# A change to a kernel

A Trainium2 kernel in Tile. Each change is traced through the code before it is run; then its result is given, and at the end why.

## The inputs

From the reference program:

~~~python
kernel_name = 'mk_perceiver_d1_seqx_r4_887c45'
~~~

The reference program's inputs, by name, type and shape:

~~~text
x: float32 [16, 64, 1024]
ctx_1024: float32 [16, 1601, 256]
mask_SxS2_ff0: float32 [64, 1601]
L0_attn_w_gate: float32 [2752, 1024]
L0_attn_w_up: float32 [2752, 1024]
L0_attn_w_down: float32 [1024, 2752]
L0_ffn_router_w: float32 [8, 1024]
L0_ffn_router_b: float32 [8]
L0_ffn_A: float32 [8, 16, 1024]
L0_ffn_Bm: float32 [8, 1024, 16]
~~~

## The kernel

This version passes the check below. Parts that the changes do not touch are left out, as marked.

~~~python
import math
from contextlib import ExitStack
import concourse.bass as bass
import concourse.tile as tile
from concourse import mybir
from concourse.masks import make_identity
# ... lines 7 to 14 stand in the diff
AX = mybir.AxisListType
PSUM = bass.MemoryType.PSUM
P = 128
B, S, D = 16, 64, 1024
T, C = 1601, 256
HD = 32
NT = B * S // P
NTC = (T + P - 1) // P
TL = T - (NTC - 1) * P
NCH = 4
CH = (T + NCH - 1) // NCH
I = 2752
IC = 344
# ... lines 28 to 34 stand in the diff
K_ZERO = I // 2
E, R = 8, 16
SCALING = 8.0 / R
EPS = 1e-5
LOWEST = -3.0e38
@with_exitstack
def tile_perceiver_layer(
    ctx: ExitStack,
    tc: tile.TileContext,
    x_in: bass.AP,
    ctx_v: bass.AP,
    ctx_t: bass.AP,
    mask: bass.AP,
# ... lines 48 to 54 stand in the diff
    out: bass.AP,
):
    nc = tc.nc
    const = ctx.enter_context(tc.tile_pool(name="const", bufs=1))
    resid = ctx.enter_context(tc.tile_pool(name="resid", bufs=1))
    small = ctx.enter_context(tc.tile_pool(name="small", bufs=4))
    ident = const.tile([P, P], F32, name="ident")
    make_identity(nc, ident)
    neg_half = const.tile([P, 1], F32, name="neg_half")
    nc.gpsimd.memset(neg_half, -0.5)
    x = [resid.tile([P, D], F32, tag=f"x{i}", name=f"x{i}") for i in range(NT)]
    class InOrder:
        def __init__(self, engine):
            self.engine = engine
        def __getattr__(self, op):
            def emit(*args, **kwargs):
# ... lines 71 to 76 stand in the diff
            nc.vector.bn_stats(st[:, j, :], xt[:, j * 512 : (j + 1) * 512])
        mv = small.tile([P, 2], F32, tag="mv", name=f"mv_{name}")
        nc.vector.bn_aggr(mv, st)
        ve = small.tile([P, 1], F32, tag="ve", name=f"ve_{name}")
        nc.vector.tensor_scalar(ve, mv[:, 1:2], EPS, None, ALU.add)
        rstd = small.tile([P, 1], F32, tag="rstd", name=f"rstd_{name}")
        nc.gpsimd.tensor_tensor(rstd, ve, neg_half, ALU.pow)
        if scale != 1.0:
            scaled = small.tile([P, 1], F32, tag="rsc", name=f"rsc_{name}")
# ... lines 86 to 100 stand in the diff
        tc.tile_pool(name="v", bufs=3) as vp,
        tc.tile_pool(name="qT", bufs=2) as qtp,
        tc.tile_pool(name="sc", bufs=2) as scp,
        tc.tile_pool(name="pT", bufs=8) as ptp,
        tc.tile_pool(name="oT", bufs=2) as otp,
        tc.tile_pool(name="ps_s", bufs=1, space=PSUM) as ps_s,
        tc.tile_pool(name="ps_t", bufs=3, space=PSUM) as ps_t,
        tc.tile_pool(name="ps_o", bufs=1, space=PSUM) as ps_o,
    ):
        mask2 = a1.tile([P, T], F32, name="mask2")
        qT, kv, oT, rs_tok = {}, {}, {}, {}
        def load_kv(b):
            kT = [ktp.tile([P, T], F32, tag="kT", name=f"kT{b}_{h}") for h in range(2)]
            for h in range(2):
                nc.sync.dma_start(kT[h], ctx_t[b, h * P : (h + 1) * P])
            v = [vp.tile([P, NTC, P], F32, tag="v", name=f"v{b}_{h}") for h in range(2)]
            full = (NTC - 1) * P
            for h in range(2):
                cols = ctx_v[b, :, h * P : (h + 1) * P]
                nc.sync.dma_start(
                    v[h][:, : NTC - 1, :], cols[:full].rearrange("(c p) d -> p c d", p=P)
                )
                nc.sync.dma_start(v[h][:TL, NTC - 1, :], cols[full:])
            kv[b] = kT, v
        def queries(i):
            mean, rstd = norm_stats(x[i], 1.0 / math.sqrt(HD), f"q{i}")
            xn = a1.tile([P, 2, 4, 4, HD], F32, tag="xn", name=f"xn{i}")
            xv = x[i].rearrange("p (h g r d) -> p h r g d", h=2, g=4, r=4)
            for h in range(2):
                dve.tensor_scalar(
                    xn[:, h], xv[:, h], mean, rstd, ALU.subtract, ALU.mult
                )
            return xn
        def turn_queries(i, xn):
            qt = qtp.tile([P, 2, 2, 4, S], F32, tag="qt", name=f"qt{i}")
            for h in range(2):
                pt = ps_t.tile([P, 4, P], F32, tag="pt", name=f"ptq{i}_{h}")
                for r in range(4):
                    pe.transpose(
                        pt[:, r, :], xn[:, h, r].rearrange("p g d -> p (g d)"), ident
                    )
                act.copy(
                    qt[:, h].rearrange("p b r s -> p r b s"),
                    pt.rearrange("p r (b s) -> p r b s", b=2),
                )
            qT[i] = qt
        class Group:
            def __init__(self, b, h, rh):
                self.b, self.h, self.rh = b, h, rh
                self.name = f"{b}_{h}_{rh}"
                self.sc, self.pT = {}, {}
            def scores(self, c):
                b, h, rh = self.b, self.h, self.rh
                if c == 0:
                    self.sc = [
                        scp.tile([P, T], F32, tag=f"sc{g}", name=f"sc{g}_{self.name}")
                        for g in range(4)
                    ]
                    self.mx = small.tile([P, 4, NCH], F32, tag="mx", name=f"mx_{self.name}")
                    self.sums = small.tile([P, 4], F32, tag="sums", name=f"sums_{self.name}")
                    if (h, rh) == (0, 1) and b + 1 < B:
                        load_kv(b + 1)
                t0, t1 = c * CH, min((c + 1) * CH, T)
                self.ps = [
                    ps_s.tile([P, CH], F32, tag=f"ps{g}", name=f"ps{g}_{self.name}_{c}")
                    for g in range(4)
                ]
                for g in range(4):
                    rows = slice(g * HD, (g + 1) * HD)
                    q = qT[b // 2][rows, h, b % 2, 2 * rh : 2 * rh + 2, :]
                    pe.matmul(
                        self.ps[g][:, : t1 - t0],
                        q.rearrange("p r s -> p (r s)"),
                        kv[b][0][h][rows, t0:t1],
# ... lines 175 to 177 left out
            def masked(self, c):
                t0, t1 = c * CH, min((c + 1) * CH, T)
                for g in range(4):
                    dve.tensor_tensor_reduce(
                        out=self.sc[g][:, t0:t1],
                        in0=self.ps[g][:, : t1 - t0],
                        in1=mask2[:, t0:t1],
                        scale=1.0,
                        scalar=LOWEST,
                        op0=ALU.add,
                        op1=ALU.max,
                        accum_out=self.mx[:, g, c : c + 1],
                    )
                if c == NCH - 1:
                    self.nm = small.tile([P, 4], F32, tag="nm", name=f"nm_{self.name}")
                    dve.tensor_reduce(self.nm, self.mx, AX.X, ALU.max, negate=True)
            def softmax(self, g):
                act.activation(
                    self.sc[g], self.sc[g], AF.Exp, bias=self.nm[:, g : g + 1], scale=1.0,
                    accum_out=self.sums[:, g : g + 1],
                )
            def turn(self, g):
                pT = ptp.tile([P, NTC, P], F32, tag="pT", name=f"pT{g}_{self.name}")
                self.pT[g] = pT
                copies = []
                for q in range(0, NTC, 4):
                    n = min(4, NTC - q)
                    pt = ps_t.tile([P, 4, P], F32, tag="pt", name=f"pt{g}_{self.name}_{q}")
                    for c in range(q, q + n):
                        w = min(P, T - c * P)
                        pe.transpose(
                            pt[:w, c - q, :], self.sc[g][:, c * P : c * P + w], ident
                        )
                    w = min(P, T - q * P)
                    copies.append((pT[:w, q : q + n, :], pt[:w, :n, :]))
                return copies
            def values(self, c0, c1):
                if c0 == 0:
                    self.po = ps_o.tile([P, P], F32, tag="po", name=f"po_{self.name}")
                po, v = self.po, kv[self.b][1][self.h]
                for c in range(c0, c1):
                    w = min(P, T - c * P)
                    for g in range(4):
                        pe.matmul(
                            po[g * HD : (g + 1) * HD, :],
                            v[:w, c, g * HD : (g + 1) * HD],
                            self.pT[g][:w, c, :],
                            start=(c == 0),
                            stop=(c == NTC - 1),
                        )
            def keep(self):
                i, bb = self.b // 2, self.b % 2
                if bb == 0 and self.h == 0 and self.rh == 0:
                    oT[i] = otp.tile([P, 2, 4, 2, S], F32, tag="oT", name=f"oT{i}")
                    rs_tok[i] = small.tile([P, 2, 4, 4], F32, tag="rs", name=f"rs{i}")
                act.copy(
                    oT[i][:, self.h, 2 * self.rh : 2 * self.rh + 2, bb, :],
                    self.po.rearrange("p (r s) -> p r s", r=2),
                )
                for rl in range(2):
                    dve.reciprocal(
                        rs_tok[i][bb * S : (bb + 1) * S, self.h, 2 * self.rh + rl, :],
                        self.sums[rl * S : (rl + 1) * S, :],
                    )
        def finish_tile(i):
            att = a1.tile([P, 2, 4, 4, HD], F32, tag="xn", name=f"att{i}")
            for h in range(2):
                pt = ps_t.tile([P, 4, P], F32, tag="pt", name=f"pto{i}_{h}")
                for r in range(4):
                    pe.transpose(
                        pt[:, r, :], oT[i][:, h, r].rearrange("p b s -> p (b s)"), ident
                    )
                dve.tensor_tensor(
                    att[:, h],
                    pt.rearrange("p r (g d) -> p r g d", g=4),
                    rs_tok[i][:, h].unsqueeze(3).to_broadcast([P, 4, 4, HD]),
                    ALU.mult,
                )
                xv = x[i].rearrange("p (h g r d) -> p h r g d", h=2, g=4, r=4)
                nc.gpsimd.tensor_tensor(xv[:, h], xv[:, h], att[:, h], ALU.add)
        nc.sync.dma_start(x[0], x_in[0:P])
        load_kv(0)
        for half in range(2):
            nc.scalar.dma_start(mask2[half * S : (half + 1) * S, :], mask)
        groups = [Group(b, h, rh) for b in range(B) for h in range(2) for rh in range(2)]
        ng = len(groups)
        quarters = [NTC * j // 4 for j in range(5)]
        turn_queries(0, queries(0))
        for c in range(NCH):
            groups[0].scores(c)
            groups[0].masked(c)
        groups[1].scores(0)
        groups[1].masked(0)
        groups[0].softmax(0)
        for n in range(ng + 1):
            new_tile = n + 2 < ng and (n + 2) % 8 == 0
            if n % 8 == 2 and n // 8 + 1 < NT:
                i = n // 8 + 1
                nc.sync.dma_start(x[i], x_in[i * P : (i + 1) * P])
            for g in range(4):
                if new_tile and g == 2:
                    turn_queries((n + 2) // 8, xn)
                part = None
                if g < 3 and n + 1 < ng:
                    part = groups[n + 1], g + 1
                elif g == 3 and n + 2 < ng:
                    part = groups[n + 2], 0
                if part:
                    part[0].scores(part[1])
                if n < ng:
                    if g < 3:
                        groups[n].softmax(g + 1)
                    copies = groups[n].turn(g)
                if part:
                    part[0].masked(part[1])
                if g == 3 and n + 1 < ng:
                    groups[n + 1].softmax(0)
                if n < ng:
                    for j, copy in enumerate(copies):
                        act.copy(*copy) if j < 2 else dve.tensor_copy(*copy)
                if new_tile and g == 0:
                    xn = queries((n + 2) // 8)
                if n > 0:
                    done = groups[n - 1]
                    done.values(quarters[g], quarters[g + 1])
                    if g == 3:
                        done.keep()
# ... lines 305 to 311 stand in the diff
        tc.tile_pool(name="s", bufs=6) as sp,
        tc.tile_pool(name="sel", bufs=1) as selp,
        tc.tile_pool(name="moe_w", bufs=1) as mw,
# ... lines 315 to 514 stand in the diff
    mask_SxS2_ff0,
    L0_attn_w_gate,
    L0_attn_w_up,
    L0_attn_w_down,
    L0_ffn_router_w,
    L0_ffn_router_b,
    L0_ffn_A,
    L0_ffn_Bm,
):
# ... lines 524 to 532 stand in the diff
    def wide(w):
        return np.asarray(w).reshape(NIC, IC, NH, P).transpose(0, 3, 2, 1)
    laid_out = {
        "x": np.asarray(x).reshape(B * S, D),
        "ctx_v": ctx_v,
        "ctx_t": ctx_v.transpose(0, 2, 1),
# ... lines 539 to 546 stand in the diff
    }
    nc = bacc.Bacc("TRN2", target_bir_lowering=False, num_devices=1)
    arrays, args = {}, []
    for name, a in laid_out.items():
        a = np.ascontiguousarray(a)
        arrays[f"in_{name}_dram"] = a
        dt = mybir.dt.from_np(a.dtype)
        args.append(nc.dram_tensor(f"in_{name}_dram", a.shape, dt, kind="ExternalInput").ap())
    args.append(nc.dram_tensor("out_0_dram", (B * S, D), F32, kind="ExternalOutput").ap())
    with tile.TileContext(nc) as tc:
        tile_perceiver_layer(tc, *args)
    r = run_bass_kernel_spmd(nc, [arrays], core_ids=[0])
    return np.asarray(r.results[0]["out_0_dram"]).reshape(B, S, D)
~~~

## The check

Each version is built for the chip and then run in the instruction-level simulator with its race detector on. The run must end, and the outputs must be finite and agree with the reference within bounds. A version can fail by a data race, a semaphore race, a deadlock, NaN or inf, wrong values, a read of memory that it has not written, or a refusal by the build. The simulator fills memory that was never written with NaN and refuses most reads of bytes that still belong to an earlier tile. Tile gives a tile its slot at its first write; tiles of one tag take their slots in the order in which the code first writes them, while other ready work may be reordered; a deadlock over slots is found when the kernel is built.

## Change 1, to the kernel above

~~~diff
--- before.py
+++ after.py
@@ -7,8 +7,8 @@
 from concourse._compat import with_exitstack
 F32 = mybir.dt.float32
 I32 = mybir.dt.int32
+BF16 = mybir.dt.bfloat16
 I16 = mybir.dt.int16
-I8 = mybir.dt.int8
 U8 = mybir.dt.uint8
 AF = mybir.ActivationFunctionType
 ALU = mybir.AluOpType
@@ -28,7 +28,6 @@
 NIC = I // IC
 NH = D // P
 NIB = (I + P - 1) // P
-IL = I - (NIB - 1) * P
 OC = 256
 NOC = D // OC
 assert I % 2 == 0
@@ -48,7 +47,6 @@
     wg: bass.AP,
     wu: bass.AP,
     wd: bass.AP,
-    wd_last: bass.AP,
     ra: bass.AP,
     router_b: bass.AP,
     bm: bass.AP,
@@ -71,6 +69,7 @@
                 return tc.keep_in_program_order(getattr(self.engine, op)(*args, **kwargs))
             return emit
     pe, dve, act = InOrder(nc.tensor), InOrder(nc.vector), InOrder(nc.scalar)
+    pool = InOrder(nc.gpsimd)
     def norm_stats(xt, scale, name):
         st = small.tile([P, 2, 6], F32, tag="st", name=f"st_{name}")
         for j in range(2):
@@ -86,15 +85,6 @@
             nc.vector.tensor_scalar(scaled, rstd, scale, None, ALU.mult)
             rstd = scaled
         return mv[:, 0:1], rstd
-    def normed_T(xt, xn, dst, pool, name):
-        mean, rstd = norm_stats(xt, 1.0, name)
-        nc.vector.tensor_scalar(xn, xt, mean, rstd, ALU.subtract, ALU.mult)
-        for g in range(2):
-            pt = pool.tile([P, 4, P], F32, tag="pt", name=f"pt_{name}_{g}")
-            for j in range(4):
-                c = 4 * g + j
-                nc.tensor.transpose(pt[:, j, :], xn[:, c * P : (c + 1) * P], ident)
-            nc.scalar.copy(dst[:, 4 * g : 4 * g + 4, :], pt)
     with (
         tc.tile_pool(name="a1", bufs=1) as a1,
         tc.tile_pool(name="kT", bufs=3) as ktp,
@@ -305,7 +295,6 @@
                 if g == 1 and n >= 9 and (n - 1) % 8 == 0:
                     finish_tile((n - 9) // 8)
         finish_tile(NT - 1)
-    pairs = [(i, i + 1) for i in range(0, NT, 2)]
     with (
         tc.tile_pool(name="ring", bufs=3) as ring,
         tc.tile_pool(name="hT", bufs=6) as htp,
@@ -315,200 +304,408 @@
         tc.tile_pool(name="moe", bufs=1) as mp,
         tc.tile_pool(name="route", bufs=4) as rp,
         tc.tile_pool(name="ps_g", bufs=3, space=PSUM) as ps_g,
-        tc.tile_pool(name="ps_x", bufs=2, space=PSUM) as ps_x,
-        tc.tile_pool(name="ps_d", bufs=3, space=PSUM) as ps_d,
+        tc.tile_pool(name="ps_x", bufs=3, space=PSUM) as ps_x,
+        tc.tile_pool(name="ps_d", bufs=2, space=PSUM) as ps_d,
     ):
-        s, hT = {}, {}
-        def normed(i):
-            s[i] = sp.tile([P, NIB * P], F32, tag="s", name=f"s{i}")
-            hT[i] = htp.tile([P, NH, P], F32, tag="hT", name=f"hT{i}")
-            normed_T(x[i], s[i][:, :D], hT[i], ps_x, f"f{i}")
-        def widen(w_dram, tiles, evacuate, name):
-            for c in range(NIC):
-                w = ring.tile([P, NH, IC], F32, tag="w", name=f"w_{name}_{c}")
-                nc.sync.dma_start(w, w_dram[c])
-                for i in tiles:
-                    pg = ps_g.tile([P, IC], F32, tag="pg", name=f"pg_{name}_{c}_{i}")
-                    for k in range(NH):
-                        nc.tensor.matmul(
-                            pg, hT[i][:, k, :], w[:, k, :],
-                            start=(k == 0), stop=(k == NH - 1),
-                        )
-                    evacuate(s[i][:, c * IC : (c + 1) * IC], pg)
-        def gate(tiles, name):
-            for i in tiles:
-                normed(i)
-            widen(wg, tiles, lambda st, pg: nc.scalar.activation(st, pg, AF.Silu), name)
-        def up(tiles, name):
-            widen(
-                wu, tiles,
-                lambda st, pg: nc.vector.tensor_tensor(st, pg, st, ALU.mult), name,
-            )
-        def drop_small(i0, i1):
-            pair = (i0, i1)
-            name = f"{i0}_{i1}"
-            si = [s[i][:, :I] for i in pair]
-            sg = [selp.tile([P, I], I8, tag=f"sg{n}", name=f"sg{i}") for n, i in enumerate(pair)]
-            eq = [selp.tile([P, I], U8, tag=f"eq{n}", name=f"eq{i}") for n, i in enumerate(pair)]
-            for n in range(2):
-                nc.scalar.activation(sg[n], si[n], AF.Sign)
-                nc.vector.tensor_scalar(
-                    si[n].bitcast(I32), si[n].bitcast(I32), 0x7FFFFFFF, None, ALU.bitwise_and
-                )
-            thr = small.tile([P, 2], F32, tag="thr", name=f"thr{name}")
-            nc.vector.memset(thr, 0.0)
-            for bit in range(30, -1, -1):
-                cand = small.tile([P, 2], F32, tag="cand", name=f"cand{name}_{bit}")
-                nc.vector.tensor_scalar(
-                    cand.bitcast(I32), thr.bitcast(I32), 1 << bit, None, ALU.bitwise_or
-                )
-                over = small.tile([P, 2], F32, tag="over", name=f"over{name}_{bit}")
-                nc.scalar.activation(
-                    eq[1], si[1], AF.Sign, bias=cand[:, 1:2], scale=-1.0,
-                    accum_out=over[:, 1:2],
-                )
-                nc.vector.tensor_scalar(
-                    eq[0], si[0], cand[:, 0:1], float(-K_ZERO), ALU.is_lt, ALU.add,
-                    accum_out=over[:, 0:1],
-                )
-                took = small.tile([P, 2], F32, tag="took", name=f"took{name}_{bit}")
-                nc.vector.scalar_tensor_tensor(took, over, 0.0, cand, ALU.is_lt, ALU.mult)
-                nc.vector.tensor_tensor(thr, thr, took, ALU.max)
-            short = small.tile([P, 1], F32, tag="short", name=f"short{name}")
-            nc.vector.tensor_scalar(
-                eq[1], si[1], thr[:, 1:2], float(-K_ZERO), ALU.is_le, ALU.add, accum_out=short
-            )
-            step = small.tile([P, 1], I32, tag="step", name=f"step{name}")
-            nc.vector.tensor_scalar(step, short, 0.0, None, ALU.is_lt)
-            thr1 = thr[:, 1:2].bitcast(I32)
-            nc.vector.tensor_tensor(thr1, thr1, step, ALU.add)
-            for n in range(2):
-                t = thr[:, n : n + 1]
-                above = small.tile([P, 1], F32, tag="above", name=f"above{name}_{n}")
-                nc.vector.tensor_scalar(
-                    eq[n], si[n], t, float(-K_ZERO), ALU.is_lt, ALU.add, accum_out=above
-                )
-                ties = small.tile([P, 1], F32, tag="ties", name=f"ties{name}_{n}")
-                nc.vector.tensor_scalar(ties, above, -1.0, None, ALU.mult)
-                nc.vector.tensor_scalar(eq[n], si[n], t, None, ALU.is_equal)
-                rank = selp.tile([P, I], I16, tag="rank", name=f"rank{name}_{n}")
-                nc.vector.tensor_tensor_scan(rank, eq[n], eq[n], 0.0, ALU.add, ALU.max)
-                nc.vector.scalar_tensor_tensor(eq[n], rank, ties, eq[n], ALU.is_gt, ALU.mult)
-                nc.vector.scalar_tensor_tensor(eq[n], si[n], t, eq[n], ALU.is_gt, ALU.add)
-                nc.vector.tensor_tensor(si[n], si[n], sg[n], ALU.mult)
-                nc.vector.tensor_tensor(si[n], si[n], eq[n], ALU.mult)
-        def turn(i):
-            for q in range(0, NIB, 4):
-                n = min(4, NIB - q)
-                pt = ps_x.tile([P, 4, P], F32, tag="pt", name=f"ptd_{i}_{q}")
-                for c in range(q, q + n):
-                    w = min(P, I - c * P)
-                    nc.tensor.transpose(
-                        pt[:w, c - q, :], s[i][:, c * P : c * P + w], ident
-                    )
-                m = n if q + n < NIB else n - 1
-                nc.scalar.copy(
-                    s[i][:, q * P : (q + m) * P], pt[:, :m, :].rearrange("p c t -> p (c t)")
-                )
-                if m < n:
-                    nc.scalar.copy(s[i][:IL, (q + m) * P : (q + n) * P], pt[:IL, m, :])
-        def down(tiles, name):
-            nb = NIB // 2
-            for o in range(NOC):
-                w = [
-                    ring.tile([P, nb, OC], F32, tag="w", name=f"w_{name}_{o}_{j}")
-                    for j in range(2)
-                ]
-                nc.sync.dma_start(w[0], wd[o, :, :nb, :])
-                nc.sync.dma_start(w[1][:, : NIB - 1 - nb, :], wd[o, :, nb:, :])
-                nc.sync.dma_start(w[1][:IL, NIB - 1 - nb, :], wd_last[o])
-                for i in tiles:
-                    pd = ps_d.tile([P, OC], F32, tag="pd", name=f"pd_{o}_{i}")
-                    for c in range(NIB):
-                        n = min(P, I - c * P)
-                        nc.tensor.matmul(
-                            pd, s[i][:n, c * P : (c + 1) * P], w[c // nb][:n, c % nb, :],
-                            start=(c == 0), stop=(c == NIB - 1),
-                        )
-                    xo = x[i][:, o * OC : (o + 1) * OC]
-                    nc.vector.tensor_tensor(xo, pd, xo, ALU.add)
         ra_sb = mw.tile([P, NH, E + E * R], F32, name="ra_sb")
         nc.scalar.dma_start(ra_sb, ra)
         bm_sb = mw.tile([E * R, D], F32, name="bm_sb")
         nc.scalar.dma_start(bm_sb, bm)
         rb_sb = mw.tile([P, E], F32, name="rb_sb")
         nc.scalar.dma_start(rb_sb, router_b.to_broadcast([P, E]))
-        def experts(i):
-            xn = mp.tile([P, D], F32, tag="xn", name=f"xn3_{i}")
-            h3T = mp.tile([P, NH, P], F32, tag="h3T", name=f"h3T_{i}")
-            normed_T(x[i], xn, h3T, ps_x, f"m{i}")
-            pl = ps_d.tile([P, E + E * R], F32, tag="pd", name=f"pl{i}")
-            for k in range(NH):
-                nc.tensor.matmul(
-                    pl, h3T[:, k, :], ra_sb[:, k, :], start=(k == 0), stop=(k == NH - 1)
-                )
+        plan = Plan({"pg": 3, "px": 3, "pd": 2})
+        add = plan.add
+        s, hT, a = {}, {}, {}
+        def transposed(src, dst, rank, name, after):
+            copies = []
+            for g in range(2):
+                box = {}
+                def turn(g=g, box=box):
+                    pt = ps_x.tile([P, 4, P], F32, tag="px", name=f"pt_{name}_{g}")
+                    for j in range(4):
+                        c = 4 * g + j
+                        pe.transpose(pt[:, j, :], src()[:, c * P : (c + 1) * P], ident)
+                    box["pt"] = pt
+                def copy(g=g, box=box):
+                    act.copy(dst()[:, 4 * g : 4 * g + 4, :], box["pt"])
+                t = add("PE", 0.55, turn, after, rank, takes="px")
+                copies.append(add("ACT", 0.55, copy, [t], 0, frees=t))
+            return copies
+        def normed(i, xn, rank, name, after):
+            box = {}
+            def stats():
+                st = small.tile([P, 2, 6], F32, tag="st", name=f"st_{name}")
+                for j in range(2):
+                    dve.bn_stats(st[:, j, :], x[i][:, j * 512 : (j + 1) * 512])
+                mv = small.tile([P, 2], F32, tag="mv", name=f"mv_{name}")
+                dve.bn_aggr(mv, st)
+                ve = small.tile([P, 1], F32, tag="ve", name=f"ve_{name}")
+                dve.tensor_scalar(ve, mv[:, 1:2], EPS, None, ALU.add)
+                box.update(mv=mv, ve=ve)
+            def power():
+                rstd = small.tile([P, 1], F32, tag="rstd", name=f"rstd_{name}")
+                pool.tensor_tensor(rstd, box["ve"], neg_half, ALU.pow)
+                box["rstd"] = rstd
+            def scale():
+                dve.tensor_scalar(
+                    xn(), x[i], box["mv"][:, 0:1], box["rstd"], ALU.subtract, ALU.mult
+                )
+            t = add("DVE", 1.75, stats, after, rank)
+            t = add("POOL", 0.6, power, [t], rank)
+            return add("DVE", 0.85, scale, [t], rank)
+        def widen(w_dram, pair, evacuate, engine, cost, after, rank, name):
+            done = {i: [] for i in pair}
+            for c in range(NIC):
+                w = {}
+                for i in pair:
+                    box = {}
+                    def unit(c=c, i=i, w=w, box=box):
+                        if not w:
+                            w[0] = ring.tile([P, NH, IC], F32, tag="w", name=f"w_{name}_{c}")
+                            nc.sync.dma_start(w[0], w_dram[c])
+                        pg = ps_g.tile([P, IC], F32, tag="pg", name=f"pg_{name}_{c}_{i}")
+                        for k in range(NH):
+                            pe.matmul(
+                                pg, hT[i][:, k, :], w[0][:, k, :],
+                                start=(k == 0), stop=(k == NH - 1),
+                            )
+                        box["pg"] = pg
+                    def out(c=c, i=i, box=box):
+                        evacuate(s[i][:, c * IC : (c + 1) * IC], box["pg"])
+                    first, last = after(c, i)
+                    t = add("PE", 4.65, unit, first, rank, takes="pg")
+                    done[i].append(add(engine, cost, out, [t] + last, 0, frees=t))
+            return done
+        def gate(pair, n, rank, after):
+            hs = {}
+            for i in pair:
+                def start(i=i):
+                    s[i] = sp.tile([P, NIB * P], F32, tag="s", name=f"s{i}")
+                    hT[i] = htp.tile([P, NH, P], F32, tag="hT", name=f"hT{i}")
+                    pool.memset(s[i][:, I:], 0.0)
+                t = add("POOL", 0.1, start, after(i), rank)
+                t = normed(i, lambda i=i: s[i][:, :D], rank, f"f{i}", [t])
+                hs[i] = transposed(
+                    lambda i=i: s[i], lambda i=i: hT[i], rank, f"f{i}", [t]
+                )
+            return widen(
+                wg, pair, lambda st, pg: act.activation(st, pg, AF.Silu), "ACT", 0.45,
+                lambda c, i: (hs[i], []), rank, f"g{n}",
+            )
+        def drop_small(pair, n, gated, after):
+            box = {}
+            def magnitudes():
+                for j, i in enumerate(pair):
+                    a[j] = selp.tile([P, I], F32, tag=f"a{j}", name=f"a{i}")
+                    box[f"junk{j}"] = selp.tile([P, I], U8, tag=f"junk{j}", name=f"junk{i}")
+                    dve.tensor_scalar(
+                        a[j].bitcast(I32), s[i][:, :I].bitcast(I32), 0x7FFFFFFF, None,
+                        ALU.bitwise_and,
+                    )
+                cand = small.tile([P, 2], I32, tag="cand", name=f"cand{n}")
+                dve.memset(cand, 1 << 30)
+                box["cand"] = cand
+            t = add("DVE", 3.4, magnitudes, gated[pair[0]] + gated[pair[1]] + after, 1)
+            for bit in range(30, -1, -1):
+                def below(bit=bit):
+                    box["over"] = small.tile([P, 2], F32, tag="over", name=f"over{n}_{bit}")
+                    dve.tensor_scalar(
+                        box["junk0"], a[0], box["cand"][:, 0:1].bitcast(F32),
+                        float(-K_ZERO), ALU.is_lt, ALU.add,
+                        accum_out=box["over"][:, 0:1],
+                    )
+                def signs():
+                    act.activation(
+                        box["junk1"], a[1], AF.Sign, bias=box["cand"][:, 1:2].bitcast(F32),
+                        scale=-1.0, accum_out=box["over"][:, 1:2],
+                    )
+                def settle(bit=bit):
+                    gone = small.tile([P, 2], I32, tag="gone", name=f"gone{n}_{bit}")
+                    dve.tensor_scalar(
+                        gone, box["over"], 0.0, float(1 << bit), ALU.is_ge, ALU.mult
+                    )
+                    cand = small.tile([P, 2], I32, tag="cand", name=f"cand{n}_{bit}")
+                    dve.scalar_tensor_tensor(
+                        cand, box["cand"], (1 << bit) >> 1, gone,
+                        ALU.bitwise_or, ALU.bitwise_xor,
+                    )
+                    box["cand"] = cand
+                t0 = add("DVE", 3.15, below, [t], 3)
+                t1 = add("ACT", 2.8, signs, [t], 3)
+                t = add("DVE", 0.35, settle, [t0, t1], 1)
+            def one_short():
+                short = small.tile([P, 1], F32, tag="short", name=f"short{n}")
+                thr1 = box["cand"][:, 1:2]
+                dve.tensor_scalar(
+                    box["junk1"], a[1], thr1.bitcast(F32), float(-K_ZERO), ALU.is_le,
+                    ALU.add, accum_out=short,
+                )
+                step = small.tile([P, 1], I32, tag="step", name=f"step{n}")
+                dve.tensor_scalar(step, short, 0.0, None, ALU.is_lt)
+                dve.tensor_tensor(thr1, thr1, step, ALU.add)
+            t = add("DVE", 3.5, one_short, [t], 2)
+            kept = {}
+            for j, i in enumerate(pair):
+                def balance(j=j):
+                    b = small.tile([P, 1], F32, tag="bal", name=f"bal{n}_{j}")
+                    act.activation(
+                        box["junk1"], a[j], AF.Sign, bias=box["cand"][:, j : j + 1].bitcast(F32),
+                        scale=-1.0, accum_out=b,
+                    )
+                    box[f"bal{j}"] = b
+                def ranks(j=j):
+                    thr = box["cand"][:, j : j + 1].bitcast(F32)
+                    eq = box["junk0"]
+                    dve.tensor_scalar(eq, a[j], thr, None, ALU.is_equal)
+                    rank = selp.tile([P, I], I16, tag=f"rank{j}", name=f"rank{n}_{j}")
+                    dve.tensor_tensor_scan(rank, eq, eq, 0.0, ALU.add, ALU.max)
+                    box[f"rank{j}"], box[f"keep{j}"] = rank, rank.bitcast(BF16)
+                def keep(j=j):
+                    rank, eq = box[f"rank{j}"], box["junk0"]
+                    thr = box["cand"][:, j : j + 1].bitcast(F32)
+                    ties = small.tile([P, 1], F32, tag="ties", name=f"ties{n}_{j}")
+                    dve.tensor_scalar(
+                        ties, rank[:, I - 1 : I], box[f"bal{j}"], 0.5, ALU.subtract, ALU.mult
+                    )
+                    dve.scalar_tensor_tensor(eq, rank, ties, eq, ALU.is_gt, ALU.mult)
+                    dve.scalar_tensor_tensor(
+                        box[f"keep{j}"], a[j], thr, eq, ALU.is_gt, ALU.add
+                    )
+                tb = add("ACT", 2.8, balance, [t], 2)
+                t = add("DVE", 7.6, ranks, [t], 2)
+                t = add("DVE", 6.4, keep, [t, tb], 2)
+                kept[i] = []
+                for c in range(NIC):
+                    def zero(c=c, i=i, j=j):
+                        cols = slice(c * IC, (c + 1) * IC)
+                        pool.tensor_tensor(
+                            s[i][:, cols], s[i][:, cols], box[f"keep{j}"][:, cols], ALU.mult
+                        )
+                    kept[i].append(add("POOL", 1.0, zero, [t], 0))
+            return kept, t
+        def turned(pair, rank, upped):
+            done = {i: [] for i in pair}
+            for q in range(0, NIB, 4):
+                n = min(4, NIB - q)
+                last = min(NIC - 1, ((q + n) * P - 1) // IC)
+                for i in pair:
+                    box = {}
+                    def turn(q=q, n=n, i=i, box=box):
+                        pt = ps_x.tile([P, 4, P], F32, tag="px", name=f"ptd_{i}_{q}")
+                        for c in range(q, q + n):
+                            pe.transpose(
+                                pt[:, c - q, :], s[i][:, c * P : (c + 1) * P], ident
+                            )
+                        box["pt"] = pt
+                    def copy(q=q, n=n, i=i, box=box):
+                        act.copy(
+                            s[i][:, q * P : (q + n) * P],
+                            box["pt"][:, :n, :].rearrange("p c t -> p (c t)"),
+                        )
+                    t = add("PE", 0.12 * n + 0.1, turn, upped[i][: last + 1], rank, takes="px")
+                    done[i].append(add("ACT", 0.52, copy, [t], 0, frees=t))
+            return done
+        def down(pair, n, rank, turns):
+            nb = NIB // 2
+            done = {i: [] for i in pair}
+            for o in range(NOC):
+                box = {}
+                for j in range(2):
+                    for i in pair:
+                        def unit(o=o, j=j, i=i, box=box):
+                            if j not in box:
+                                box[j] = ring.tile(
+                                    [P, nb, OC], F32, tag="w", name=f"w_d{n}_{o}_{j}"
+                                )
+                                nc.sync.dma_start(box[j], wd[o, :, j * nb : (j + 1) * nb, :])
+                            if j == 0:
+                                box["pd", i] = ps_d.tile(
+                                    [P, OC], F32, tag="pd", name=f"pd_{o}_{i}"
+                                )
+                            for c in range(nb):
+                                b = j * nb + c
+                                pe.matmul(
+                                    box["pd", i], s[i][:, b * P : (b + 1) * P], box[j][:, c, :],
+                                    start=(b == 0), stop=(b == NIB - 1),
+                                )
+                        def out_add(o=o, i=i, box=box):
+                            xo = x[i][:, o * OC : (o + 1) * OC]
+                            dve.tensor_tensor(xo, box["pd", i], xo, ALU.add)
+                        quads = turns[i][: 3 if j == 0 else 6]
+                        t = add("PE", 4.75, unit, quads, rank, takes="pd" if j == 0 else None)
+                        if j == 0:
+                            box["first", i] = t
+                        else:
+                            t.deps.append(box["first", i])
+                            done[i].append(
+                                add("DVE", 0.45, out_add, [t], 0, frees=box["first", i])
+                            )
+            return done
+        def experts(i, after):
+            box = {}
             def row(name, width=E):
                 return rp.tile([P, width], F32, tag=name, name=f"{name}_{i}")
-            lg, nm, p, tot = row("lg"), row("nm", 1), row("p"), row("tot", 1)
-            nc.vector.tensor_tensor(lg, pl[:, :E], rb_sb, ALU.add)
-            nc.vector.tensor_reduce(nm, lg, AX.X, ALU.max, negate=True)
-            nc.scalar.activation(p, lg, AF.Exp, bias=nm, scale=1.0, accum_out=tot)
-            rt = row("rt", 1)
-            nc.vector.reciprocal(rt, tot)
-            pr = row("pr")
-            nc.vector.tensor_scalar(pr, p, rt, None, ALU.mult)
             def first_largest(v, name):
                 m, eq, n, one = (
                     row(f"m{name}", 1), row(f"eq{name}"), row(f"n{name}"), row(f"one{name}"),
                 )
-                nc.vector.tensor_reduce(m, v, AX.X, ALU.max)
-                nc.vector.tensor_scalar(eq, v, m, None, ALU.is_equal)
-                nc.vector.tensor_tensor_scan(n, eq, eq, 0.0, ALU.add, ALU.max)
-                nc.vector.scalar_tensor_tensor(one, n, 1.0, eq, ALU.is_equal, ALU.mult)
+                dve.tensor_reduce(m, v, AX.X, ALU.max)
+                dve.tensor_scalar(eq, v, m, None, ALU.is_equal)
+                dve.tensor_tensor_scan(n, eq, eq, 0.0, ALU.add, ALU.max)
+                dve.scalar_tensor_tensor(one, n, 1.0, eq, ALU.is_equal, ALU.mult)
                 return m, one
-            m1, one1 = first_largest(pr, "1")
-            rest = row("rest")
-            nc.vector.scalar_tensor_tensor(rest, one1, -4.0, pr, ALU.mult, ALU.add)
-            m2, one2 = first_largest(rest, "2")
-            den, rden, sel, wt = row("den", 1), row("rden", 1), row("sel"), row("wt")
-            nc.vector.tensor_tensor(den, m1, m2, ALU.add)
-            nc.vector.reciprocal(rden, den)
-            nc.vector.tensor_tensor(sel, one1, one2, ALU.add)
-            nc.vector.scalar_tensor_tensor(wt, pr, rden, sel, ALU.mult, ALU.mult)
-            hw = mp.tile([P, E, R], F32, tag="hw", name=f"hw{i}")
-            nc.vector.tensor_tensor(
-                hw,
-                pl[:, E:].rearrange("p (e r) -> p e r", e=E),
-                wt.unsqueeze(2).to_broadcast([P, E, R]),
-                ALU.mult,
+            def h3T():
+                return s[i][:, D : 2 * D].rearrange("p (c t) -> p c t", c=NH)
+            def logits():
+                pl = ps_x.tile([P, E + E * R], F32, tag="px", name=f"pl{i}")
+                for k in range(NH):
+                    pe.matmul(
+                        pl, h3T()[:, k, :], ra_sb[:, k, :],
+                        start=(k == 0), stop=(k == NH - 1),
+                    )
+                box["pl"] = pl
+            def biased():
+                lg, nm = row("lg"), row("nm", 1)
+                dve.tensor_tensor(lg, box["pl"][:, :E], rb_sb, ALU.add)
+                dve.tensor_reduce(nm, lg, AX.X, ALU.max, negate=True)
+                box.update(lg=lg, nm=nm)
+            def exponentials():
+                p, tot = row("p"), row("tot", 1)
+                act.activation(
+                    p, box["lg"], AF.Exp, bias=box["nm"], scale=1.0, accum_out=tot
+                )
+                box.update(p=p, tot=tot)
+            def weigh():
+                rt = row("rt", 1)
+                dve.reciprocal(rt, box["tot"])
+                pr = row("pr")
+                dve.tensor_scalar(pr, box["p"], rt, None, ALU.mult)
+                m1, one1 = first_largest(pr, "1")
+                rest = row("rest")
+                dve.scalar_tensor_tensor(rest, one1, -4.0, pr, ALU.mult, ALU.add)
+                m2, one2 = first_largest(rest, "2")
+                den, rden, sel, wt = row("den", 1), row("rden", 1), row("sel"), row("wt")
+                dve.tensor_tensor(den, m1, m2, ALU.add)
+                dve.reciprocal(rden, den)
+                dve.tensor_tensor(sel, one1, one2, ALU.add)
+                dve.scalar_tensor_tensor(wt, pr, rden, sel, ALU.mult, ALU.mult)
+                hw = mp.tile([P, E, R], F32, tag="hw", name=f"hw{i}")
+                dve.tensor_tensor(
+                    hw,
+                    box["pl"][:, E:].rearrange("p (e r) -> p e r", e=E),
+                    wt.unsqueeze(2).to_broadcast([P, E, R]),
+                    ALU.mult,
+                )
+                box["hw"] = hw
+            def turn():
+                ph = ps_x.tile([P, P], F32, tag="px", name=f"ph{i}")
+                pe.transpose(ph, box["hw"].rearrange("p e r -> p (e r)"), ident)
+                box["ph"] = ph
+            def copy():
+                hwT = mp.tile([E * R, P], F32, tag="hwT", name=f"hwT{i}")
+                act.copy(hwT, box["ph"])
+                box["hwT"] = hwT
+            t = normed(i, lambda: s[i][:, :D], 1, f"m{i}", after)
+            copies = transposed(lambda: s[i], h3T, 0, f"m{i}", [t])
+            tl = add("PE", 2.1, logits, copies, 0, takes="px")
+            t = add("DVE", 0.4, biased, [tl], 1)
+            t = add("ACT", 0.5, exponentials, [t], 0)
+            t = add("DVE", 3.6, weigh, [t], 1, frees=tl)
+            t = add("PE", 0.2, turn, [t], 0, takes="px")
+            t = add("ACT", 0.3, copy, [t], 0, frees=t)
+            done = []
+            for j in range(2):
+                cols = slice(j * 512, (j + 1) * 512)
+                def back(j=j, cols=cols):
+                    py = ps_x.tile([P, 512], F32, tag="px", name=f"py{i}_{j}")
+                    pe.matmul(py, box["hwT"], bm_sb[:, cols], start=True, stop=True)
+                    box["py", j] = py
+                def result(j=j, cols=cols):
+                    dve.scalar_tensor_tensor(
+                        s[i][:, cols], box["py", j], SCALING, x[i][:, cols],
+                        ALU.mult, ALU.add,
+                    )
+                    if j == 1:
+                        nc.sync.dma_start(out[i * P : (i + 1) * P, :], s[i][:, :D])
+                tb = add("PE", 0.9, back, [t], 0, takes="px")
+                done.append(add("DVE", 0.7, result, [tb], 0, frees=tb))
+            return done
+        pairs = [(i, i + 1) for i in range(0, NT, 2)]
+        order = ["g0", "g1", "g2", "u0", "d0", "u1", "g3", "d1", "u2", "d2", "u3", "d3"]
+        rank = {name: 10 + 10 * j for j, name in enumerate(order)}
+        gated = [
+            gate(pair, n, rank[f"g{n}"], lambda i: []) for n, pair in enumerate(pairs[:3])
+        ]
+        ends, chosen = {}, []
+        for n, pair in enumerate(pairs):
+            kept, t = drop_small(pair, n, gated[n], chosen)
+            chosen = [t]
+            upped = widen(
+                wu, pair, lambda st, pg: dve.tensor_tensor(st, pg, st, ALU.mult), "DVE", 0.52,
+                lambda c, i, kept=kept: (kept[i][:1], [kept[i][c]]), rank[f"u{n}"], f"u{n}",
             )
-            ph = ps_d.tile([P, P], F32, tag="pd", name=f"ph{i}")
-            nc.tensor.transpose(ph, hw.rearrange("p e r -> p (e r)"), ident)
-            hwT = mp.tile([E * R, P], F32, tag="hwT", name=f"hwT{i}")
-            nc.scalar.copy(hwT, ph)
-            res = mp.tile([P, D], F32, tag="res", name=f"res{i}")
-            for n in range(2):
-                cols = slice(n * 512, (n + 1) * 512)
-                py = ps_d.tile([P, 512], F32, tag="pd", name=f"pe{i}_{n}")
-                nc.tensor.matmul(py, hwT, bm_sb[:, cols], start=True, stop=True)
-                nc.vector.scalar_tensor_tensor(
-                    res[:, cols], py, SCALING, x[i][:, cols], ALU.mult, ALU.add
-                )
-            nc.scalar.dma_start(out[i * P : (i + 1) * P, :], res)
-        gate(pairs[0], "g0")
-        gate(pairs[1], "g1")
-        for n, pair in enumerate(pairs):
-            drop_small(*pair)
+            turns = turned(pair, rank[f"u{n}"] - 1, upped)
+            downed = down(pair, n, rank[f"d{n}"], turns)
+            for i in pair:
+                ends[i] = experts(i, downed[i])
             if n == 0:
-                gate(pairs[2], "g2")
-            up(pair, f"u{n}")
-            for i in pair:
-                turn(i)
-            down(pair, f"d{n}")
-            if n == 0:
-                gate(pairs[3], "g3")
-            for i in pair:
-                experts(i)
+                gated.append(
+                    gate(pairs[3], 3, rank["g3"], lambda i: ends[i - 6])
+                )
+        plan.run()
+class Plan:
+    class Task:
+        def __init__(self, engine, cost, emit, deps, rank, takes):
+            self.engine, self.cost, self.emit = engine, cost, emit
+            self.deps, self.rank, self.takes = list(deps), rank, takes
+            self.freed_by, self.end = None, None
+    def __init__(self, buffers):
+        self.buffers, self.tasks = buffers, []
+    def add(self, engine, cost, emit, deps, rank, takes=None, frees=None):
+        task = self.Task(engine, cost, emit, deps, rank, takes)
+        if frees:
+            frees.freed_by = task
+        self.tasks.append(task)
+        return task
+    def run(self):
+        hop = 0.1
+        waiting = {e: [] for e in ("PE", "DVE", "ACT", "POOL")}
+        for n, task in enumerate(self.tasks):
+            task.key = (task.rank, n)
+            waiting[task.engine].append(task)
+        for tasks in waiting.values():
+            tasks.sort(key=lambda task: task.key)
+        free = dict.fromkeys(waiting, 0.0)
+        taken = {kind: [] for kind in self.buffers}
+        now, left = 0.0, len(self.tasks)
+        while left:
+            started = False
+            for engine, tasks in waiting.items():
+                if free[engine] > now:
+                    continue
+                for task in tasks:
+                    if any(
+                        d.end is None or d.end + hop * (d.engine != engine) > now + 1e-9
+                        for d in task.deps
+                    ):
+                        continue
+                    if task.takes:
+                        held = taken[task.takes]
+                        count = self.buffers[task.takes]
+                        if len(held) >= count:
+                            by = held[-count].freed_by
+                            if by.end is None or by.end + hop > now + 1e-9:
+                                continue
+                        held.append(task)
+                    task.emit()
+                    task.end = free[engine] = now + task.cost
+                    tasks.remove(task)
+                    left -= 1
+                    started = True
+                    break
+            if not started:
+                later = [t for t in free.values() if t > now + 1e-9]
+                now = min(later + [now + hop]) if later else now + hop
 def kernel(
     x,
     ctx_1024,
@@ -524,9 +721,8 @@
     import numpy as np
     import concourse.bacc as bacc
     from concourse.bass_utils import run_bass_kernel_spmd
-    cut = (NIB - 1) * P
     ctx_v = np.asarray(ctx_1024)
-    w_down = np.asarray(L0_attn_w_down)
+    w_down = np.pad(np.asarray(L0_attn_w_down), ((0, 0), (0, NIB * P - I)))
     router_a = np.concatenate(
         [np.asarray(L0_ffn_router_w), np.asarray(L0_ffn_A).reshape(E * R, D)]
     )
@@ -539,8 +735,7 @@
         "mask": np.asarray(mask_SxS2_ff0),
         "wg": wide(L0_attn_w_gate),
         "wu": wide(L0_attn_w_up),
-        "wd": w_down[:, :cut].reshape(NOC, OC, NIB - 1, P).transpose(0, 3, 2, 1),
-        "wd_last": w_down[:, cut:].reshape(NOC, OC, IL).transpose(0, 2, 1),
+        "wd": w_down.reshape(NOC, OC, NIB, P).transpose(0, 3, 2, 1),
         "ra": router_a.reshape(E + E * R, NH, P).transpose(2, 1, 0),
         "router_b": np.asarray(L0_ffn_router_b).reshape(1, E),
         "bm": np.asarray(L0_ffn_Bm).transpose(0, 2, 1).reshape(E * R, D),
~~~

### Trace

1. The hunks, in order.
 - Dtypes: BF16 in, I8 out. `IL` and `wd_last` go.
 - `pool = InOrder(nc.gpsimd)` is new; the old `normed_T` and the early `pairs` go.
 - Pools: `ps_x` 3 banks, `ps_d` 2, tag `px`.
 - MLP and experts become closures handed to `Plan`, which calls them in the order of a modelled clock. Tiles pass between closures through `box`.
 - `selp` holds `a0/a1`, `junk0/junk1`, `rank0/rank1`; `rank` is reused as BF16 `keep`. `small` has new tags `gone`, `bal`.
 - Host: `w_down` is padded to 22*128 = 2816 columns.

2. PSUM: 3 + 3 + 2 = 8 banks. The `pg` tile is 1376 B; `pt` and `py` are 2048 B. Each fits a bank.

3. SBUF in bytes per partition: const 544; x 32768; `small` 672*4 = 2688; ring 3*11264 = 33792; hT 24576; s 6*11264 = 67584; selp 22016 + 5504 + 11008 = 38528; mw 4352 + 4096 + 32 = 8480; mp 1024; route 19*32*4 = 2432. The sum is 212416, under about 212,800 by about 400. The Trainium skill gives about 208 KiB usable, so it fits narrowly.

4. Padding. `pool.memset(s[i][:, I:], 0.0)` zeroes columns 2752 to 2815. `normed` and gate write below 2752, so block 21 transposes 64 data rows and 64 zero rows, meeting zero weights. Every byte is written, so this closes.

5. In-place writes. Does `turned` overwrite columns still to be read? The copy for q writes the same columns that its transpose read, and that transpose has deps `upped[i][: last + 1]`; for q=0, last = 511//344 = 1, so 688 columns are up. The chunk crossing column 512 has already been evacuated. Closed.

6. Threshold arithmetic. `cand` starts at 1<<30; `settle` forms `(cand | next bit) ^ gone`, where `gone` is the bit if `over >= 0`. That is the old search. In `keep`, ties = (E - (L - G))/2 with E + L + G = 2752 gives 1376 - L, the old value. `eq` holds its values before `keep` overwrites `rank`, and the final write reads `a`, `thr` and `eq`, not `rank`. Closed.

7. Ring slots. Could four `w` be opened with one tile's units undone? In `widen`, tile i1 waits for `kept[i][:1]`, about 14 later than i0. An idle PE would run c=0..3 for i0 alone and open a fourth `w`. For pair 0, g0 ends near 81, the search near 194, keep j=1 near 226. PE has g1 and g2 (32 units of 4.65) until about 233, at lower rank number, so both tiles are ready when u0 starts. Later pairs are behind still more PE work by rough count. No failure shown here.

8. Names across closures. `below` makes the tile: `box["over"] = small.tile([P, 2], ...)`, writing column 0. `signs` writes `accum_out=box["over"][:, 1:2]`. `settle` reads the whole `box["over"]`. Who guarantees that `below` is called before `signs`? The tasks are `t0 = add("DVE", 3.15, below, [t], 3)` and `t1 = add("ACT", 2.8, signs, [t], 3)`. Both depend only on `t`; nothing makes t1 depend on t0.

9. First trip, pair 0. `t` is `magnitudes` on DVE. At `t.end` DVE is free and `below` is ready with no hop. `signs` needs `d.end + hop`, 0.1 later. DVE takes `below` first unless a task of smaller key is ready. Gate evacuations are on ACT, and the `normed` stats have ranks 20 and 30, above 3. So for pair 0 the order holds by timing: below at 0 to 3.15, signs at 0.1 to 2.9, settle at 3.15 to 3.5. All 31 bits go this way.

10. Middle trips, pair 1. Its search starts about 229 (after magnitudes) and u0 runs on PE from about 233. The u evacuations are `dve.tensor_tensor(st, pg, st, ALU.mult)`, engine DVE, rank 0, cost 0.52. One becomes ready about every 4.65.
 - Ready during `below`: it runs at 3.15, before `settle`; the cycle lasts 4.02. Harmless.
 - Ready during `settle` (phase 3.15 to 3.5): at `t.end` DVE scans by key, takes rank 0 before rank 3, and is busy until t.end + 0.52. The clock moves by at most `now + hop`. At t.end + 0.1 ACT finds `signs` ready and, if free, calls it. `below` is called only at t.end + 0.52.

11. Does an arrival land in that 0.35 window? With an evacuation per cycle, the phase advances 4.65 - 4.02 = 0.63 a trip and wraps after about five, so each wrap hits with a chance of roughly 0.35/0.63. The `turned` tasks (0.58 on PE) shift the phase further. u0 has 16 evacuations; during the searches of pairs 1 to 3 there are also u1 and perhaps others, the `out_add` tasks (rank 0) and the experts' DVE tasks (ranks 0 and 1). That makes several wraps. An ACT busy with a copy hides a hit only now and then. Missing every time is improbable, though the exact phases were not carried through all trips.

12. What a hit does. `signs` reads `box["over"]` from the previous bit and writes column 1 of that old tile. `below` then binds a new tile and fills column 0. `settle` runs `dve.tensor_scalar(gone, box["over"], 0.0, ...)` over both columns: column 1 of the new tile has no writer. The `over` tag has 4 slots, already cycled by 31 bits of pair 0, so the bytes are an earlier tile's. The simulator refuses such a read. Semaphores generated by Tile do not help, since the closure named the wrong tile.

13. A variant: if rank-0 work becomes ready during `magnitudes` of a later pair, `signs` runs before any `below` of that `box`, and `box["over"]` does not exist, a Python error while building. For pair 1 no u0 evacuation is ready before about 238, after the first bit. For pair 2 it depends on the phase of d0's `out_add`, about one chance in three.

14. The other `box` links: `power`, `scale`, `copy`, `out` and `weigh` each depend on their maker. In `down`, `t.deps.append(box["first", i])` orders the accumulation. `balance` uses `junk1` and `cand` after `one_short`, and `ranks` and `keep` chain. In `widen`, either unit may load `w`, since the test is `if not w`. Only `over` is unordered.

15. Weighing. Space, banks, padding and the selection arithmetic close. The fault is the missing edge from `below` to `signs`: harmless for pair 0, likely met in pair 1 once u0's rank-0 evacuations compete for DVE. The forecast is a read of column 1 of an `over` tile that was never written, with the build-time missing key as the lesser alternative, and a pass only if every arrival misses the window.

Verdict before the run: it reads memory that it has not written, or goes out of bounds (chance of passing: 14 in 100).

### Result

The version read memory that it had not written, or went out of bounds.

~~~text
RuntimeError: Attempt to read data for sbuf tensor over1_25_14763 (id: 1056) accessed memory that's potentially conflicting with
  - over1_29_14689 (line 411, id: 1042)
~~~

## Trying a fix

Steps 8 to 12 found it. The message names pair 1, bit 25: `over1_25` is read while its bytes still belong to `over1_29`, four bits and four `small` slots earlier. Whichever closure comes first must make that bit's tile; an added edge would reshuffle the plan.

~~~diff
--- before.py
+++ after.py
@@ -408,20 +408,25 @@
             t = add("DVE", 3.4, magnitudes, gated[pair[0]] + gated[pair[1]] + after, 1)
             for bit in range(30, -1, -1):
-                def below(bit=bit):
-                    box["over"] = small.tile([P, 2], F32, tag="over", name=f"over{n}_{bit}")
+                def over(bit=bit):
+                    if ("over", bit) not in box:
+                        box["over", bit] = small.tile(
+                            [P, 2], F32, tag="over", name=f"over{n}_{bit}"
+                        )
+                    return box["over", bit]
+                def below(over=over):
                     dve.tensor_scalar(
                         box["junk0"], a[0], box["cand"][:, 0:1].bitcast(F32),
                         float(-K_ZERO), ALU.is_lt, ALU.add,
-                        accum_out=box["over"][:, 0:1],
-                    )
-                def signs():
+                        accum_out=over()[:, 0:1],
+                    )
+                def signs(over=over):
                     act.activation(
                         box["junk1"], a[1], AF.Sign, bias=box["cand"][:, 1:2].bitcast(F32),
-                        scale=-1.0, accum_out=box["over"][:, 1:2],
-                    )
-                def settle(bit=bit):
+                        scale=-1.0, accum_out=over()[:, 1:2],
+                    )
+                def settle(bit=bit, over=over):
                     gone = small.tile([P, 2], I32, tag="gone", name=f"gone{n}_{bit}")
                     dve.tensor_scalar(
-                        gone, box["over"], 0.0, float(1 << bit), ALU.is_ge, ALU.mult
+                        gone, over(), 0.0, float(1 << bit), ALU.is_ge, ALU.mult
                     )
                     cand = small.tile([P, 2], I32, tag="cand", name=f"cand{n}_{bit}")
~~~

Each bit now has one tile whichever closure runs first, and `settle` follows both writers. Tasks, costs and edges stay, so `Plan` calls the closures in the order that already built without a slot deadlock. The `over` tag keeps four slots and no space is added. What remains is a fault after pair 1's search that the early stop hid, in the in-place transposes, the experts or the values; steps 4 to 6 found none there. Chance of passing: 80 in 100.

The patched version passed the check.

The run confirms that one tile per bit, made by whichever closure comes first, removes the refused read; the patched version was not run on a chip. It cures the fault, adds no edge and gives up no overlap. "Must make" is too strong: any earlier task that both closures depend on could make it. "Steps 4 to 6 found none there" says nothing of the experts, which those steps do not treat. No further place shows the slip.

## Why change 1 failed

The rule that decides is the check's: the simulator refuses most reads of bytes that still belong to an earlier tile, and it refused this one. It comes from the check's text; the missing dependency comes from the code. Before the change one straight-line loop made `over` ahead of both writes.

By the code a chip would decide that bit of the pair's second tile from a leftover sum of signs, so rows in which that sum turns out the test `ALU.is_ge` against 0.0 differently from the right sum get a wrong threshold (not run).

The trace in hindsight. Steps 8, 10 and 12 decided it. Recounting gives 3.15 + 0.52 + 0.35 = 4.02, a drift of 0.63, and 212416 bytes with about 400 spare. Bit 25 is the sixth trip of pair 1, and about the fourth in which u0's evacuations likely compete (the first is ready near 238 by step 13), so the hit came within step 11's "wraps after about five". The message does not name the competing task.

Step 11's chance and step 7's PE timing were estimates. The simulator ran, so the build found no slot deadlock (step 7), had space (step 3) and met no missing key (step 13) on this schedule. The patched version lacks step 13's fault too: `over()` makes the tile at the first call, even if that call comes from `signs`.

To carry over. When straight-line code becomes closures emitted by a scheduler, check that whichever closure creates a shared tile is a dependency, directly or through other tasks, of every other closure that looks it up by name, and that the name is not bound anew before they have all looked; or that the lookup itself creates the tile when it is missing, under a key of its own for each trip. Under one key for all trips the lookup would find the previous tile. Tile's ordering cannot help when a closure is emitted against the previous tile.
